# A change to a kernel

A Trainium2 kernel in Tile. Each change is traced through the code before it is run; then its result is given, and at the end why.

## The inputs

The reference program's inputs, by name, type and shape:

~~~text
x: float32 [4, 1024, 512]
ctx_768: float32 [4, 1024, 384]
L0_xattn_Wq: float32 [512, 1024]
L0_xattn_Wk: float32 [384, 1024]
L0_xattn_Wv: float32 [384, 1024]
L0_xattn_Wo: float32 [1024, 512]
L0_xattn_bo: float32 [512]
L0_xattn_gamma: float32 [512]
L0_xattn_beta: float32 [512]
L1_xattn_norm_w: float32 [512]
L1_xattn_wq: float32 [512, 512]
L1_xattn_wkv: float32 [384, 1024]
L1_xattn_wout: float32 [512, 512]
~~~

## The kernel

This version passes the check below. Lines that stand in the diff are not repeated here, as marked.

~~~python
# ... lines 1 to 3 stand in the diff
import concourse.tile as tile
from concourse import mybir
from concourse._compat import with_exitstack
from concourse.masks import make_identity
F32 = mybir.dt.float32
AF = mybir.ActivationFunctionType
ALU = mybir.AluOpType
AX = mybir.AxisListType
P = 128
S = 1024
NT = S // P
DQ = 512
NQ = DQ // P
DC = 384
NC_ = DC // P
H = 16
HD0 = 64
INNER = H * HD0
# ... lines 22 to 45 stand in the diff
    for i, n in enumerate(("gamma", "beta", "norm_w")):
        nc.scalar.dma_start(cols[:, i, :], a[n])
    bo = const.tile([P, DQ], F32, name="bo")
    nc.scalar.dma_start(bo, a["bo"].partition_broadcast(P))
    cos = const.tile([P, NT, HD1], F32, name="cos")
# ... lines 51 to 234 stand in the diff
            nc.vector.tensor_mul(heads(t1), heads(pp), spread(c_))
            nc.vector.tensor_mul(heads(t2)[:, :, :, :hd], heads(pp)[:, :, :, hd:], spread(s_[:, :, :hd]))
# ... lines 237 to 243 stand in the diff
            nc.gpsimd.tensor_scalar_max(sm, ss, EPS_L2 * EPS_L2)
            ri = sb.tile([P, nh], F32, tag="ri", bufs=2, name=f"{name}_r{t0}")
            rsqrt(ri, sm)
            nc.gpsimd.tensor_mul(
                t2.rearrange("p (h d) -> p h d", d=HD1),
# ... lines 249 to 254 stand in the diff
                    nc.tensor.transpose(
                        pt[:, (g * TH + i) * P : (g * TH + i + 1) * P],
# ... lines 257 to 342 stand in the diff
    emb = np.concatenate([freqs, freqs], axis=-1)
    cos, sin = np.cos(emb).astype(np.float32), np.sin(emb).astype(np.float32)
    sin[:, : HD1 // 2] *= -1
    return [np.ascontiguousarray(v.reshape(NT, P, HD1).transpose(1, 0, 2)) for v in (cos, sin)]
def kernel(**inputs):
    import concourse.bacc as bacc
    from concourse.bass_utils import run_bass_kernel_spmd as run
    def by_feature(v):
        return np.ascontiguousarray(np.asarray(v).reshape(NQ, P).T)
    L0, L1 = "L0_xattn_", "L1_xattn_"
    given = {n: np.ascontiguousarray(inputs[n]) for n in ("x", "ctx_768")}
    given |= {n: np.ascontiguousarray(inputs[L0 + n]) for n in ("Wq", "Wk", "Wv", "Wo", "bo")}
    given |= {n: by_feature(inputs[L0 + n]) for n in ("gamma", "beta")}
    given |= {n: np.ascontiguousarray(inputs[L1 + n]) for n in ("wq", "wkv", "wout")}
    given["norm_w"] = by_feature(inputs[L1 + "norm_w"])
    given["cos"], given["sin"] = _rope_tables()
    nc = bacc.Bacc("TRN2", target_bir_lowering=False, num_devices=1)
    arrays = {f"in_{n}_dram": v for n, v in given.items()}
    aps = {n: nc.dram_tensor(f"in_{n}_dram", v.shape, F32, kind="ExternalInput").ap() for n, v in given.items()}
    out = nc.dram_tensor("out_0_dram", given["x"].shape, F32, kind="ExternalOutput").ap()
    with tile.TileContext(nc) as tc:
        xattn_kernel(tc, aps, out)
    r = run(nc, [arrays], core_ids=[0])
    return r.results[0]["out_0_dram"]
~~~

## The check

Each version is built for the chip and then run in the instruction-level simulator with its race detector on. The run must end, and the outputs must be finite and agree with the reference within bounds. A version can fail by a data race, a semaphore race, a deadlock, NaN or inf, wrong values, a read of memory that it has not written, or a refusal by the build. The simulator fills memory that was never written with NaN and refuses most reads of bytes that still belong to an earlier tile. Tile gives a tile its slot at its first write; tiles of one tag take their slots in the order in which the code first writes them, while other ready work may be reordered; a deadlock over slots is found when the kernel is built.

## Change 1, to the kernel above

~~~diff
--- before.py
+++ after.py
@@ -1,3 +1,4 @@
+from collections import deque
 from contextlib import ExitStack
 import numpy as np
 import concourse.bass as bass
@@ -22,24 +23,53 @@
 NPAIR = INNER // P
 HD1 = 32
 NGRP = DQ // P
+FH = DQ // 2
 EPS = 1e-5
 EPS_L2 = 1e-12
+class Units:
+    def __init__(self):
+        self.todo = deque()
+        self.owed = 0.0
+    def add(self, units):
+        self.todo.extend(units)
+    def total(self):
+        return sum(c for c, _ in self.todo)
+    def fill(self, us):
+        self.owed += us
+        while self.todo and self.owed > 0:
+            c, f = self.todo.popleft()
+            f()
+            self.owed -= c
+        if not self.todo:
+            self.owed = min(self.owed, 0.0)
+    def drain(self):
+        while self.todo:
+            self.todo.popleft()[1]()
+        self.owed = 0.0
 @with_exitstack
 def xattn_kernel(ctx: ExitStack, tc: tile.TileContext, a: dict, out: bass.AP):
     nc = tc.nc
     x, c = a["x"], a["ctx_768"]
     B = x.shape[0]
     const = ctx.enter_context(tc.tile_pool(name="const", bufs=1))
-    wts = ctx.enter_context(tc.tile_pool(name="wts", bufs=1))
     sb = ctx.enter_context(tc.tile_pool(name="sb", bufs=2))
     ps_s = ctx.enter_context(tc.tile_pool(name="ps_s", bufs=2, space=bass.MemoryType.PSUM))
-    ps_1 = ctx.enter_context(tc.tile_pool(name="ps_1", bufs=4, space=bass.MemoryType.PSUM))
+    ps_t = ctx.enter_context(tc.tile_pool(name="ps_t", bufs=2, space=bass.MemoryType.PSUM))
+    ps_f = ctx.enter_context(tc.tile_pool(name="ps_f", bufs=2, space=bass.MemoryType.PSUM))
+    ctx.enter_context(tc.manual_schedule())
     def bank(name):
-        return ps_1.tile([P, 512], F32, tag="bank", name=name)
+        return ps_f.tile([P, 512], F32, tag="f", name=name)
+    def tbank(name):
+        return ps_t.tile([P, 512], F32, tag="t", name=name)
+    turn = [0]
+    def evac(dst, src):
+        turn[0] ^= 1
+        if turn[0]:
+            nc.scalar.copy(dst, src)
+        else:
+            nc.vector.tensor_copy(dst, src)
     ident = const.tile([P, P], F32, name="ident")
     make_identity(nc, ident)
-    ones = const.tile([P, HD0], F32, name="ones")
-    nc.gpsimd.memset(ones, 1.0)
     nhalf = const.tile([P, 16], F32, name="nhalf")
     nc.gpsimd.memset(nhalf, -0.5)
     cols = const.tile([P, 3, NQ], F32, name="cols")
@@ -51,184 +81,287 @@
     nc.scalar.dma_start(cos, a["cos"])
     sin = const.tile([P, NT, HD1], F32, name="sin")
     nc.scalar.dma_start(sin, a["sin"])
-    wkv = wts.tile([P, NC_, 2 * DQ], F32, name="wkv")
-    wq1 = wts.tile([P, NQ, DQ], F32, name="wq1")
-    wo0 = wts.tile([P, NPAIR, DQ], F32, name="wo0")
-    wo1 = wts.tile([P, NGRP, DQ], F32, name="wo1")
-    def load_resident():
-        nc.scalar.dma_start(wo0, a["Wo"].rearrange("(n p) m -> p n m", p=P))
-        nc.scalar.dma_start(wkv, a["wkv"].rearrange("(n p) m -> p n m", p=P))
-        nc.scalar.dma_start(wq1, a["wq"].rearrange("(n p) m -> p n m", p=P))
-        nc.scalar.dma_start(wo1, a["wout"].rearrange("(n p) m -> p n m", p=P))
     def rsqrt(o, v):
         nc.gpsimd.tensor_tensor(o, v, nhalf[:, : v.shape[1]], ALU.pow)
-    def project_T(dst, w, src, nk, name):
-        for h in range(2):
-            pp = bank(f"{name}_{h}")
-            for k in range(nk):
-                nc.tensor.matmul(pp, w[:, k, :], src[h][:, k, :], start=k == 0, stop=k == nk - 1)
-            nc.any.tensor_copy(dst[:, h * 512 : (h + 1) * 512], pp)
-    def add_projection(xt, lhs, w, t, n, name):
-        pp = bank(name)
-        for i in range(n):
-            nc.tensor.matmul(pp, lhs[i][:, t * P : (t + 1) * P], w[:, i, :], start=i == 0, stop=i == n - 1)
-        nc.vector.tensor_add(xt, xt, pp)
-    def load_batch(b):
-        xt = []
-        ct = []
-        for h in range(2):
+    def context_units(b, ct):
+        raws = {}
+        def load(h):
             for t in range(4 * h, 4 * h + 4):
-                xt.append(sb.tile([P, DQ], F32, tag="x", bufs=8, name=f"x_{b}_{t}"))
-                nc.sync.dma_start(xt[t], x[b, t * P : (t + 1) * P, :])
-            raw = sb.tile([P, 4, DC], F32, tag="wide", bufs=3, name=f"c_{b}_{h}")
-            nc.sync.dma_start(raw, c[b, h * 512 : (h + 1) * 512, :].rearrange("(t p) d -> p t d", p=P))
-            cT = sb.tile([P, NC_, 512], F32, tag="ctxT", bufs=2, name=f"cT_{b}_{h}")
-            for k in range(NC_):
-                pp = bank(f"ptc_{b}_{h}_{k}")
-                for t in range(4):
-                    nc.tensor.transpose(pp[:, t * P : (t + 1) * P], raw[:, t, k * P : (k + 1) * P], ident)
-                nc.any.tensor_copy(cT[:, k, :], pp)
-            ct.append(cT)
-        return xt, ct
-    def norm_T(xt, b, layer):
+                raws[t] = sb.tile([P, DC], F32, tag="row", bufs=5, name=f"c_{b}_{t}")
+                nc.sync.dma_start(raws[t], c[b, t * P : (t + 1) * P, :])
+        def turn_over(h, k):
+            if k == 0:
+                ct.append(sb.tile([P, NC_, 512], F32, tag="ctxT", bufs=2, name=f"cT_{b}_{h}"))
+            pp = bank(f"ptc_{b}_{h}_{k}")
+            for t in range(4):
+                nc.tensor.transpose(pp[:, t * P : (t + 1) * P], raws[4 * h + t][:, k * P : (k + 1) * P], ident)
+            evac(ct[h][:, k, :], pp)
         res = []
         for h in range(2):
-            xh = sb.tile([P, 4, DQ], F32, tag="wide", bufs=3, name=f"xh{layer}_{b}_{h}")
+            res.append((0.0, lambda h=h: load(h)))
+            res += [(0.45, lambda h=h, k=k: turn_over(h, k)) for k in range(NC_)]
+        return res
+    def norm_units(b, layer, hT, rows):
+        got = {}
+        def stats(h):
+            src = rows(h)
             rs = sb.tile([P, 4], F32, tag="rs", bufs=2, name=f"rs{layer}_{b}_{h}")
+            xn = []
             if layer == 0:
                 mv = sb.tile([P, 4, 2], F32, tag="mv", bufs=2, name=f"mv_{b}_{h}")
                 for t in range(4):
                     st = sb.tile([P, 6], F32, tag="st", bufs=2, name=f"st_{b}_{h}_{t}")
-                    nc.vector.bn_stats(st, xt[4 * h + t])
+                    nc.vector.bn_stats(st, src[t])
                     nc.vector.bn_aggr(mv[:, t, :], st)
                 ve = sb.tile([P, 4], F32, tag="ve", bufs=2, name=f"ve_{b}_{h}")
                 nc.gpsimd.tensor_scalar(ve, mv[:, :, 1], 1.0, EPS, ALU.mult, ALU.add)
                 rsqrt(rs, ve)
                 for t in range(4):
                     nc.vector.tensor_scalar(
-                        xh[:, t, :], xt[4 * h + t], mv[:, t, 0:1], rs[:, t : t + 1], ALU.subtract, ALU.mult
+                        src[t], src[t], mv[:, t, 0:1], rs[:, t : t + 1], ALU.subtract, ALU.mult
                     )
-                    nc.gpsimd.tensor_add(xt[4 * h + t], xt[4 * h + t], bo)
+                xn = src
             else:
                 ss = sb.tile([P, 4], F32, tag="ve", bufs=2, name=f"ss_{b}_{h}")
                 for t in range(4):
-                    nc.scalar.activation(xh[:, t, :], xt[4 * h + t], AF.Square, accum_out=ss[:, t : t + 1])
+                    xn.append(sb.tile([P, DQ], F32, tag="row", bufs=5, name=f"xn_{b}_{h}_{t}"))
+                    nc.scalar.activation(xn[t], src[t], AF.Square, accum_out=ss[:, t : t + 1])
                 ms = sb.tile([P, 4], F32, tag="ms", bufs=2, name=f"ms_{b}_{h}")
                 nc.gpsimd.tensor_scalar(ms, ss, 1.0 / DQ, EPS, ALU.mult, ALU.add)
                 rsqrt(rs, ms)
                 for t in range(4):
-                    nc.vector.tensor_scalar_mul(xh[:, t, :], xt[4 * h + t], rs[:, t : t + 1])
-            hT = sb.tile([P, NQ, 512], F32, tag="hT", bufs=2, name=f"hT{layer}_{b}_{h}")
-            for k in range(NQ):
-                pp = bank(f"pth{layer}_{b}_{h}_{k}")
-                for t in range(4):
-                    nc.tensor.transpose(pp[:, t * P : (t + 1) * P], xh[:, t, k * P : (k + 1) * P], ident)
-                if layer == 0:
-                    nc.scalar.activation(
-                        hT[:, k, :], pp, AF.Identity, bias=cols[:, 1, k : k + 1], scale=cols[:, 0, k : k + 1]
-                    )
-                else:
-                    nc.vector.tensor_scalar_mul(hT[:, k, :], pp, cols[:, 2, k : k + 1])
-            res.append(hT)
-        return res
-    def load_pair_weights(b, p):
+                    nc.vector.tensor_scalar_mul(xn[t], src[t], rs[:, t : t + 1])
+            got[h] = xn
+        def turn_over(h, k):
+            if k == 0:
+                hT.append(sb.tile([P, NQ, 512], F32, tag="hT", bufs=2, name=f"hT{layer}_{b}_{h}"))
+            pp = bank(f"pth{layer}_{b}_{h}_{k}")
+            for t in range(4):
+                nc.tensor.transpose(pp[:, t * P : (t + 1) * P], got[h][t][:, k * P : (k + 1) * P], ident)
+            if layer == 0:
+                nc.scalar.activation(
+                    hT[h][:, k, :], pp, AF.Identity, bias=cols[:, 1, k : k + 1], scale=cols[:, 0, k : k + 1]
+                )
+            else:
+                nc.vector.tensor_scalar_mul(hT[h][:, k, :], pp, cols[:, 2, k : k + 1])
+        return [
+            [(0.0, lambda h=h: stats(h))] + [(0.45, lambda h=h, k=k: turn_over(h, k)) for k in range(NQ)]
+            for h in range(2)
+        ]
+    def load_rows(b):
+        def rows(h):
+            res = []
+            for t in range(4 * h, 4 * h + 4):
+                r = sb.tile([P, DQ], F32, tag="row", bufs=5, name=f"xr_{b}_{t}")
+                nc.sync.dma_start(r, x[b, t * P : (t + 1) * P, :])
+                res.append(r)
+            return res
+        return rows
+    def load_x(b, xt):
+        for t in range(NT):
+            xt.append(sb.tile([P, DQ], F32, tag="x", bufs=8, name=f"x_{b}_{t}"))
+            nc.sync.dma_start(xt[t], x[b, t * P : (t + 1) * P, :])
+            nc.gpsimd.tensor_add(xt[t], xt[t], bo)
+    def add_units(xt, lhs, w, name, cs, then=None):
+        n = len(cs)
+        def one(t, i, pp=[None]):
+            if i == 0:
+                pp[0] = bank(f"{name}_{t}")
+            nc.tensor.matmul(
+                pp[0], lhs(cs[i])[:, t * P : (t + 1) * P], w(cs[i]), start=i == 0, stop=i == n - 1
+            )
+            if i == n - 1:
+                nc.vector.tensor_add(xt[t], xt[t], pp[0])
+                if then is not None:
+                    then(t)
+        return [[(0.86, lambda t=t, i=i: one(t, i)) for i in range(n)] for t in range(NT)]
+    def pair_load(b, p):
         w = sb.tile([P, NQ + 2 * NC_, P], F32, tag="wpair", bufs=2, name=f"w_{b}_{p}")
         f = slice(p * P, (p + 1) * P)
         nc.sync.dma_start(w[:, :NQ, :], a["Wq"][:, f].rearrange("(n p) m -> p n m", p=P))
         nc.sync.dma_start(w[:, NQ : NQ + NC_, :], a["Wk"][:, f].rearrange("(n p) m -> p n m", p=P))
         nc.sync.dma_start(w[:, NQ + NC_ :, :], a["Wv"][:, f].rearrange("(n p) m -> p n m", p=P))
         return w
-    QB = 256
-    def pair0(b, p, hT, ct):
-        w = load_pair_weights(b, p)
+    def pair_units(b, p, w, hT, ct, res):
         n = f"{b}_{p}"
-        kT = sb.tile([P, S], F32, tag="qk", bufs=5, name=f"kT0_{n}")
-        project_T(kT, w[:, NQ : NQ + NC_, :], ct, NC_, f"pk0_{n}")
-        v = sb.tile([P, NT, P], F32, tag="v", bufs=2, name=f"v0_{n}")
-        for h in range(2):
-            pp = bank(f"pv0_{n}_{h}")
-            for t in range(4):
-                for k in range(NC_):
+        def project(what, src, w0, nk, h, k, st={}):
+            if h == 0 and k == 0:
+                res[what] = sb.tile([P, S], F32, tag="qk", bufs=6, name=f"{what}0_{n}")
+            if k == 0:
+                st["pp"] = bank(f"p{what}0_{n}_{h}")
+            nc.tensor.matmul(st["pp"], w[:, w0 + k, :], src[h][:, k, :], start=k == 0, stop=k == nk - 1)
+            if k == nk - 1:
+                evac(res[what][:, h * 512 : (h + 1) * 512], st["pp"])
+        def values(h, t, st={}):
+            if h == 0 and t == 0:
+                res["v"] = sb.tile([P, NT, P], F32, tag="v", bufs=2, name=f"v0_{n}")
+            if t == 0:
+                st["pp"] = bank(f"pv0_{n}_{h}")
+            for k in range(NC_):
+                nc.tensor.matmul(
+                    st["pp"][:, t * P : (t + 1) * P],
+                    ct[h][:, k, t * P : (t + 1) * P],
+                    w[:, NQ + NC_ + k, :],
+                    start=k == 0,
+                    stop=k == NC_ - 1,
+                )
+            if t == 3:
+                evac(res["v"][:, 4 * h : 4 * h + 4, :].rearrange("p t f -> p (t f)"), st["pp"])
+        return (
+            [(0.86, lambda h=h, k=k: project("kT", ct, NQ, NC_, h, k)) for h in range(2) for k in range(NC_)]
+            + [(0.86, lambda h=h, k=k: project("qT", hT, 0, NQ, h, k)) for h in range(2) for k in range(NQ)]
+            + [(0.66, lambda h=h, t=t: values(h, t)) for h in range(2) for t in range(4)]
+        )
+    BQ = 2
+    r = [slice(j * HD0, (j + 1) * HD0) for j in range(2)]
+    class Attention0:
+        def __init__(self, b, units):
+            self.b, self.u = b, units
+            self.turned = None
+            self.blocks = deque()
+            self.e, self.rb, self.eT = {}, {}, {}
+        def scores(self, p, i, pr):
+            n = f"{self.b}_{p}_{i}"
+            sc = [ps_s.tile([P, S], F32, tag="s", name=f"s0_{n}_{j}") for j in range(2)]
+            for kb in range(2):
+                for j in range(2):
                     nc.tensor.matmul(
-                        pp[:, t * P : (t + 1) * P],
-                        ct[h][:, k, t * P : (t + 1) * P],
-                        w[:, NQ + NC_ + k, :],
-                        start=k == 0,
-                        stop=k == NC_ - 1,
+                        sc[j][:, kb * 512 : (kb + 1) * 512],
+                        pr["qT"][r[j], i * P : (i + 1) * P],
+                        pr["kT"][r[j], kb * 512 : (kb + 1) * 512],
+                        start=True,
+                        stop=True,
                     )
-            nc.any.tensor_copy(v[:, 4 * h : 4 * h + 4, :].rearrange("p t f -> p (t f)"), pp)
-        qT = sb.tile([P, S], F32, tag="qk", bufs=5, name=f"qT0_{n}")
-        project_T(qT, w[:, :NQ, :], hT, NQ, f"pq0_{n}")
-        vals = sb.tile([P, S], F32, tag="vals", bufs=5, name=f"vals0_{n}")
-        for qb in range(S // QB):
-            eT = [sb.tile([P, NT, QB], F32, tag="wide", bufs=3, name=f"eT_{n}_{qb}_{j}") for j in range(2)]
-            rT = bank(f"rT_{n}_{qb}")
-            for i in range(QB // P):
-                q0 = qb * QB + i * P
-                rb = sb.tile([P, P], F32, tag="rb", bufs=2, name=f"rb_{n}_{qb}_{i}")
-                sc = []
-                for j in range(2):
-                    sc.append(ps_s.tile([P, S], F32, tag="s", name=f"s0_{n}_{qb}_{i}_{j}"))
-                r = [slice(j * HD0, (j + 1) * HD0) for j in range(2)]
-                for kb in range(2):
-                    for j in range(2):
-                        nc.tensor.matmul(
-                            sc[j][:, kb * 512 : (kb + 1) * 512],
-                            qT[r[j], q0 : q0 + P],
-                            kT[r[j], kb * 512 : (kb + 1) * 512],
-                            start=True,
-                            stop=True,
-                        )
-                for j in range(2):
-                    m = sb.tile([P, 1], F32, tag="m", bufs=4, name=f"m_{n}_{qb}_{i}_{j}")
-                    nc.vector.tensor_reduce(m, sc[j], AX.X, ALU.max, negate=True)
-                    e = sb.tile([P, S], F32, tag="e", bufs=3, name=f"e0_{n}_{qb}_{i}_{j}")
-                    l = sb.tile([P, 1], F32, tag="l", bufs=4, name=f"l_{n}_{qb}_{i}_{j}")
-                    nc.scalar.activation(e, sc[j], AF.Exp, bias=m, accum_out=l)
-                    li = sb.tile([P, 1], F32, tag="li", bufs=4, name=f"li_{n}_{qb}_{i}_{j}")
-                    nc.vector.reciprocal(li, l)
-                    nc.gpsimd.tensor_scalar(rb[:, r[j]], ones, li, HD0**-0.5, ALU.mult, ALU.mult)
-                    for g in range(2):
-                        pp = bank(f"pe_{n}_{qb}_{i}_{j}_{g}")
-                        for k in range(4):
-                            nc.tensor.transpose(
-                                pp[:, k * P : (k + 1) * P], e[:, (4 * g + k) * P : (4 * g + k + 1) * P], ident
-                            )
-                        to = eT[j][:, 4 * g : 4 * g + 4, i * P : (i + 1) * P]
-                        of = pp.rearrange("p (k q) -> p k q", q=P)
-                        if g == 0:
-                            nc.vector.tensor_copy(to, of)
-                        else:
-                            nc.scalar.copy(to, of)
-                nc.tensor.transpose(rT[:, i * P : (i + 1) * P], rb, ident)
-            rs = sb.tile([P, QB], F32, tag="rTs", bufs=2, name=f"rTs_{n}_{qb}")
-            nc.scalar.copy(rs, rT[:, :QB])
-            av = bank(f"av_{n}_{qb}")
+            return sc
+        def step(self, p, i, pr, us):
+            n = f"{self.b}_{p}_{i}"
+            sc = self.scores(p, i, pr)
+            m = sb.tile([P, 2], F32, tag="m", bufs=3, name=f"m_{n}")
+            l = sb.tile([P, 2], F32, tag="l", bufs=3, name=f"l_{n}")
+            li = sb.tile([P, 2], F32, tag="li", bufs=3, name=f"li_{n}")
+            e = [sb.tile([P, S], F32, tag="e", bufs=4, name=f"e0_{n}_{j}") for j in range(2)]
+            def top(j):
+                nc.vector.tensor_reduce(m[:, j : j + 1], sc[j], AX.X, ALU.max, negate=True)
+            def exp(j):
+                nc.scalar.activation(e[j], sc[j], AF.Exp, bias=m[:, j : j + 1], accum_out=l[:, j : j + 1])
+            top(0)
+            self.turn_over(0, 0)
+            self.turn_over(0, 1)
+            exp(0)
+            top(1)
+            self.u.fill(us * 0.4)
+            self.turn_over(1, 0)
+            exp(1)
+            self.u.fill(us * 0.4)
+            self.turn_over(1, 1)
+            whole = bool(self.blocks)
+            self.turned_over()
+            self.u.fill(us * 0.2)
+            if whole:
+                self.product()
+            nc.vector.reciprocal(li, l)
+            rb = sb.tile([P, P], F32, tag="rb", bufs=4, name=f"rb_{n}")
+            nc.gpsimd.tensor_scalar(
+                rb.rearrange("p (j d) -> p j d", j=2),
+                li.unsqueeze(2).to_broadcast([P, 2, HD0]),
+                HD0**-0.5,
+                0.0,
+                ALU.mult,
+                ALU.add,
+            )
+            self.turned = (p, i, pr, e, rb)
+        def turn_over(self, j, g):
+            if self.turned is None:
+                return
+            p, i, pr, e, rb = self.turned
+            key = (p, i // BQ)
+            if (j, g) == (0, 0) and i % BQ == 0:
+                self.eT[key] = [
+                    sb.tile([P, NT, BQ * P], F32, tag="big", bufs=4, name=f"eT_{self.b}_{p}_{i}_{jj}")
+                    for jj in range(2)
+                ]
+                self.rb[key] = []
+            if (j, g) == (0, 0):
+                self.rb[key].append(rb)
+            pp = tbank(f"pe_{self.b}_{p}_{i}_{j}_{g}")
+            for k in range(4):
+                nc.tensor.transpose(
+                    pp[:, k * P : (k + 1) * P], e[j][:, (4 * g + k) * P : (4 * g + k + 1) * P], ident
+                )
+            i0 = i % BQ
+            to = self.eT[key][j][:, 4 * g : 4 * g + 4, i0 * P : (i0 + 1) * P]
+            of = pp.rearrange("p (k q) -> p k q", q=P)
+            if g == 0:
+                nc.scalar.copy(to, of)
+            else:
+                nc.vector.tensor_copy(to, of)
+        def turned_over(self):
+            if self.turned is not None:
+                p, i, pr, _, _ = self.turned
+                if i % BQ == BQ - 1:
+                    self.blocks.append((p, i // BQ, pr))
+                self.turned = None
+        def product(self):
+            p, q, pr = self.blocks.popleft()
+            n = f"{self.b}_{p}_{q}"
+            eT = self.eT.pop((p, q))
+            W = BQ * P
+            rT = tbank(f"rT_{n}")
+            for k, rb in enumerate(self.rb.pop((p, q))):
+                nc.tensor.transpose(rT[:, k * P : (k + 1) * P], rb, ident)
+            rs = sb.tile([P, W], F32, tag="rTs", bufs=2, name=f"rTs_{n}")
+            nc.scalar.copy(rs, rT[:, :W])
+            av = bank(f"av_{n}")
             for k in range(NT):
                 for j in range(2):
-                    nc.tensor.matmul(av[r[j], :QB], v[:, k, r[j]], eT[j][:, k, :], start=k == 0, stop=k == NT - 1)
-            nc.vector.tensor_mul(vals[:, qb * QB : (qb + 1) * QB], av[:, :QB], rs)
-        return vals
+                    nc.tensor.matmul(
+                        av[r[j], :W], pr["v"][:, k, r[j]], eT[j][:, k, :], start=k == 0, stop=k == NT - 1
+                    )
+            if q == 0:
+                pr["vals"] = sb.tile([P, S], F32, tag="vals", bufs=6, name=f"vals0_{self.b}_{p}")
+            nc.vector.tensor_mul(pr["vals"][:, q * W : (q + 1) * W], av[:, :W], rs)
+        def finish(self):
+            for j in range(2):
+                for g in range(2):
+                    self.turn_over(j, g)
+                    self.u.fill(0.9)
+            self.turned_over()
+            while self.blocks:
+                self.u.fill(1.8)
+                self.product()
     TH = 2
-    FH = DQ // 2
-    def rotated_T(dst, src, nk, w, half, name):
-        for t0 in range(0, NT, TH):
-            pp = bank(f"{name}_p{t0}")
-            for i in range(TH):
-                t = t0 + i
-                for k in range(nk):
-                    nc.tensor.matmul(
-                        pp[:, i * FH : (i + 1) * FH],
-                        src[t // 4][:, k, (t % 4) * P : (t % 4 + 1) * P],
-                        w[:, k, half * FH : (half + 1) * FH],
-                        start=k == 0,
-                        stop=k == nk - 1,
-                    )
-            hd = HD1 // 2
-            def heads(ap):
-                return ap.rearrange("p (t h d) -> p t h d", t=TH, d=HD1)
-            def spread(ap):
-                return ap.unsqueeze(2).to_broadcast([P, TH, FH // HD1, ap.shape[2]])
+    def half_load(half):
+        f0, f1 = half * FH, (half + 1) * FH
+        wk = sb.tile([P, NC_, 2, FH], F32, tag="wkv", bufs=1, name=f"wkv_{half}")
+        for i in range(2):
+            nc.sync.dma_start(
+                wk[:, :, i, :], a["wkv"][:, i * DQ + f0 : i * DQ + f1].rearrange("(n p) m -> p n m", p=P)
+            )
+        wq = sb.tile([P, NQ, FH], F32, tag="wpair", bufs=2, name=f"wq1_{half}")
+        nc.sync.dma_start(wq, a["wq"][:, f0:f1].rearrange("(n p) m -> p n m", p=P))
+        return wk, wq
+    def rotated_units(dst, src, nk, w, name):
+        hd, nh = HD1 // 2, TH * FH // HD1
+        tiles = {}
+        def heads(ap):
+            return ap.rearrange("p (t h d) -> p t h d", t=TH, d=HD1)
+        def spread(ap):
+            return ap.unsqueeze(2).to_broadcast([P, TH, FH // HD1, ap.shape[2]])
+        def project(t0, i):
+            if i == 0:
+                tiles[t0] = [bank(f"{name}_p{t0}")]
+            pp = tiles[t0][0]
+            t = t0 + i
+            for k in range(nk):
+                nc.tensor.matmul(
+                    pp[:, i * FH : (i + 1) * FH],
+                    src[t // 4][:, k, (t % 4) * P : (t % 4 + 1) * P],
+                    w(k),
+                    start=k == 0,
+                    stop=k == nk - 1,
+                )
+            if i < TH - 1:
+                return
             c_, s_ = cos[:, t0 : t0 + TH, :], sin[:, t0 : t0 + TH, :]
             t1 = sb.tile([P, TH * FH], F32, tag="t1", bufs=2, name=f"{name}_a{t0}")
             t2 = sb.tile([P, TH * FH], F32, tag="t2", bufs=2, name=f"{name}_b{t0}")
@@ -237,7 +370,9 @@
             nc.vector.tensor_mul(heads(t2)[:, :, :, hd:], heads(pp)[:, :, :, :hd], spread(s_[:, :, hd:]))
             nc.gpsimd.tensor_add(t1, t1, t2)
             nc.gpsimd.tensor_mul(t2, t1, t1)
-            nh = TH * FH // HD1
+            tiles[t0] = [t1, t2]
+        def lengths(t0):
+            t1, t2 = tiles[t0]
             ss = sb.tile([P, nh], F32, tag="ss", bufs=2, name=f"{name}_s{t0}")
             nc.vector.tensor_reduce(ss, t2.rearrange("p (h d) -> p h d", d=HD1), AX.X, ALU.add)
             sm = sb.tile([P, nh], F32, tag="sm", bufs=2, name=f"{name}_m{t0}")
@@ -249,6 +384,10 @@
                 t1.rearrange("p (h d) -> p h d", d=HD1),
                 ri.unsqueeze(2).to_broadcast([P, nh, HD1]),
             )
+        def turn_over(t0):
+            if t0 == 0:
+                dst.extend(sb.tile([P, S], F32, tag="qk", bufs=6, name=f"{name}_{g}") for g in range(2))
+            t2 = tiles.pop(t0)[1]
             pt = bank(f"{name}_t{t0}")
             for g in range(2):
                 for i in range(TH):
@@ -257,86 +396,231 @@
                         t2[:, i * FH + g * P : i * FH + (g + 1) * P],
                         ident,
                     )
+            nc.scalar.copy(dst[0][:, t0 * P : (t0 + TH) * P], pt[:, : TH * P])
+            nc.vector.tensor_copy(dst[1][:, t0 * P : (t0 + TH) * P], pt[:, TH * P :])
+        cost = 0.44 * nk
+        res = []
+        for t0 in range(0, NT + TH, TH):
+            if t0 < NT:
+                res.append((cost, lambda t0=t0: project(t0, 0)))
+            if t0 > 0:
+                res.append((0.0, lambda t0=t0: lengths(t0 - TH)))
+            if t0 < NT:
+                res.append((cost, lambda t0=t0: project(t0, 1)))
+            if t0 > 0:
+                res.append((0.45, lambda t0=t0: turn_over(t0 - TH)))
+        return res
+    def value_units(b, half, wk, ct, v):
+        def one(t0, i, st={}):
+            if t0 == 0 and i == 0:
+                for g in range(2):
+                    v.append(
+                        sb.tile([P, NT, 4, 2, HD1], F32, tag="big", bufs=4, name=f"v1_{b}_{half}_{g}")
+                    )
+                    nc.gpsimd.memset(v[g][:, :, :, 1, :], 1.0)
+            if i == 0:
+                st["pp"] = bank(f"pv1_{b}_{half}_{t0}")
+            t = t0 + i
+            for k in range(NC_):
+                nc.tensor.matmul(
+                    st["pp"][:, i * FH : (i + 1) * FH],
+                    ct[t // 4][:, k, (t % 4) * P : (t % 4 + 1) * P],
+                    wk[:, k, 1, :],
+                    start=k == 0,
+                    stop=k == NC_ - 1,
+                )
+            if i == TH - 1:
+                pv = st["pp"].rearrange("p (t g h d) -> p g t h d", t=TH, g=2, d=HD1)
+                nc.scalar.copy(v[0][:, t0 : t0 + TH, :, 0, :], pv[:, 0])
+                nc.vector.tensor_copy(v[1][:, t0 : t0 + TH, :, 0, :], pv[:, 1])
+        return [(1.3, lambda t0=t0, i=i: one(t0, i)) for t0 in range(0, NT, TH) for i in range(TH)]
+    class Attention1:
+        def __init__(self, b, units):
+            self.b, self.u = b, units
+            self.last = None
+            self.av = None
+        def step(self, half, g, qb, k, kT, qT, v, res, us):
+            n = f"{self.b}_{half}_{g}_{qb}_{k}"
+            sc = [ps_s.tile([P, 2, 512], F32, tag="s", name=f"s1_{n}_{u}") for u in range(2)]
+            for j in range(4):
+                rr = slice(j * HD1, (j + 1) * HD1)
+                nc.tensor.matmul(
+                    sc[j // 2][:, j % 2, :],
+                    kT[g][rr, k * P : (k + 1) * P],
+                    qT[g][rr, qb * 512 : (qb + 1) * 512],
+                    start=True,
+                    stop=True,
+                )
+            es = []
+            for u in range(2):
+                e = sb.tile([P, 2, 512], F32, tag="e", bufs=4, name=f"e1_{n}_{u}")
+                nc.scalar.activation(e, sc[u], AF.Exp, scale=float(np.sqrt(np.float32(HD1))))
+                es.append(e)
+            self.product()
+            self.u.fill(us)
+            self.last = (half, g, qb, k, v, es, res)
+        def product(self):
+            if self.last is None:
+                return
+            half, g, qb, k, v, es, res = self.last
+            n = f"{self.b}_{half}_{g}_{qb}"
+            if k == 0:
+                self.av = [tbank(f"av1_{n}_{u}") for u in range(2)]
+            for j in range(4):
+                u, rr = j // 2, slice(j % 2 * 2 * HD1, (j % 2 + 1) * 2 * HD1)
+                nc.tensor.matmul(
+                    self.av[u][rr, :],
+                    v[g][:, k, j].rearrange("p c d -> p (c d)"),
+                    es[u][:, j % 2, :],
+                    start=k == 0,
+                    stop=k == NT - 1,
+                )
+            if k == NT - 1:
+                self.divide(half, g, qb, res)
+            self.last = None
+        def divide(self, half, g, qb, res):
+            n = f"{self.b}_{half}_{g}_{qb}"
+            if qb == 0:
+                res.append(sb.tile([P, S], F32, tag="vals", bufs=6, name=f"o1_{self.b}_{half}_{g}"))
+            o = res[-1]
+            got = []
+            for u in range(2):
+                s = sb.tile([P, 512], F32, tag="avs", bufs=2, name=f"avs_{n}_{u}")
+                if u == 0:
+                    nc.vector.tensor_copy(s, self.av[u])
+                else:
+                    nc.scalar.copy(s, self.av[u])
+                got.append(s)
+            rc = [sb.tile([P, 512], F32, tag="rc", bufs=2, name=f"rc_{n}_{u}") for u in range(2)]
+            for j in range(4):
+                u, r0 = j // 2, j % 2 * 2 * HD1
+                nc.vector.reciprocal(rc[u][r0 : r0 + HD1], got[u][r0 + HD1 : r0 + 2 * HD1])
+            for j in range(4):
+                u, r0 = j // 2, j % 2 * 2 * HD1
+                nc.gpsimd.tensor_mul(
+                    o[j * HD1 : (j + 1) * HD1, qb * 512 : (qb + 1) * 512],
+                    got[u][r0 : r0 + HD1],
+                    rc[u][r0 : r0 + HD1],
+                )
+    def wo_load(src, i, name):
+        w = sb.tile([P, 2, DQ], F32, tag="wo", bufs=2, name=name)
+        nc.sync.dma_start(w, src[i * 2 * P : (i + 1) * 2 * P, :].rearrange("(n p) m -> p n m", p=P))
+        return w
+    def flat(lists):
+        return [u for lst in lists for u in lst]
+    def prepare_units(b):
+        st = {"ct": [], "hT": [], "pairs": [{} for _ in range(NPAIR)]}
+        def load():
+            st["w"] = pair_load(b, 0)
+        def first():
+            return pair_units(b, 0, st["w"], st["hT"], st["ct"], st["pairs"][0])
+        norms = norm_units(b, 0, st["hT"], load_rows(b))
+        units = [(0.0, load)] + context_units(b, st["ct"]) + flat(norms)
+        return st, units, first
+    work = Units()
+    st, units, first = prepare_units(0)
+    work.add(units)
+    work.drain()
+    work.add(first())
+    work.drain()
+    tail = []
+    for b in range(B):
+        ct, hT, pairs = st["ct"], st["hT"], st["pairs"]
+        xt = []
+        att = Attention0(b, work)
+        w = {}
+        wo = {}
+        for p in range(NPAIR):
+            if p + 1 < NPAIR:
+                w[p + 1] = pair_load(b, p + 1)
+                proj = pair_units(b, p + 1, w[p + 1], hT, ct, pairs[p + 1])
+            else:
+                proj = []
+                wk, wq = half_load(0)
+                kT = []
+                proj = rotated_units(kT, ct, NC_, lambda k, wk=wk: wk[:, k, 0, :], f"k1_{b}_0")
+            other = []
+            if p < 2:
+                other = tail[p * len(tail) // 2 : (p + 1) * len(tail) // 2]
+            elif p % 2 == 0:
+                if p == 2:
+                    load_x(b, xt)
+                i = p // 2 - 1
+                wo[i] = wo_load(a["Wo"], i, f"wo0_{b}_{i}")
+                outs = add_units(
+                    xt,
+                    lambda n: pairs[n]["vals"],
+                    lambda n, i=i: wo[i][:, n % 2, :],
+                    f"po0_{b}_{i}",
+                    (p - 2, p - 1),
+                )
+                other = flat(outs[:4])
+            else:
+                other = flat(outs[4:])
+            work.add(proj)
+            left = sum(c for c, _ in other)
+            for i in range(NT):
+                if i == 2:
+                    work.add(other)
+                    left = 0.0
+                att.step(p, i, pairs[p], (work.total() + left) / (NT - i))
+            work.drain()
+        wo[3] = wo_load(a["Wo"], 3, f"wo0_{b}_3")
+        wo1 = [wo_load(a["wout"], i, f"wo1_{b}_{i}") for i in range(2)]
+        outs = add_units(
+            xt, lambda n: pairs[n]["vals"], lambda n: wo[3][:, n % 2, :], f"po0_{b}_3", (6, 7)
+        )
+        att.finish()
+        xnT = []
+        norms = norm_units(b, 1, xnT, lambda h: xt[4 * h : 4 * h + 4])
+        v, qT = [], []
+        values = value_units(b, 0, wk, ct, v)
+        work.add(flat(outs[:4]))
+        work.add(norms[0][:1])
+        work.add(flat(outs[4:]))
+        work.add(norms[0][1:] + norms[1][:1])
+        work.add(values[:4])
+        work.add(norms[1][1:])
+        work.add(rotated_units(qT, xnT, NQ, lambda k: wq[:, k, :], f"q1_{b}_0"))
+        work.add(values[4:])
+        work.drain()
+        att1 = Attention1(b, work)
+        o = []
+        first = None
+        for half in range(2):
+            if half == 0:
+                wk1, wq1 = half_load(1)
+                kT1, qT1, v1 = [], [], []
+                work.add(rotated_units(kT1, ct, NC_, lambda k: wk1[:, k, 0, :], f"k1_{b}_1"))
+                work.add(value_units(b, 1, wk1, ct, v1))
+                work.add(rotated_units(qT1, xnT, NQ, lambda k: wq1[:, k, :], f"q1_{b}_1"))
+            elif b + 1 < B:
+                st, units, first = prepare_units(b + 1)
+                work.add(units)
+            n = 0
             for g in range(2):
-                nc.any.tensor_copy(dst[g][:, t0 * P : (t0 + TH) * P], pt[:, g * TH * P : (g + 1) * TH * P])
-    def half1(b, half, ct, xnT):
-        n = f"{b}_{half}"
-        kT = [sb.tile([P, S], F32, tag="qk", bufs=5, name=f"kT1_{n}_{g}") for g in range(2)]
-        rotated_T(kT, ct, NC_, wkv, half, f"k1_{n}")
-        v = [sb.tile([P, NT, 4, 2, HD1], F32, tag="v", bufs=2, name=f"v1_{n}_{g}") for g in range(2)]
-        for g in range(2):
-            nc.gpsimd.memset(v[g][:, :, :, 1, :], 1.0)
-        for t0 in range(0, NT, TH):
-            pp = bank(f"pv1_{n}_{t0}")
-            for i in range(TH):
-                t = t0 + i
-                for k in range(NC_):
-                    nc.tensor.matmul(
-                        pp[:, i * FH : (i + 1) * FH],
-                        ct[t // 4][:, k, (t % 4) * P : (t % 4 + 1) * P],
-                        wkv[:, k, DQ + half * FH : DQ + (half + 1) * FH],
-                        start=k == 0,
-                        stop=k == NC_ - 1,
-                    )
-            for g in range(2):
-                nc.any.tensor_copy(
-                    v[g][:, t0 : t0 + TH, :, 0, :],
-                    pp.rearrange("p (t g h d) -> p g t h d", t=TH, g=2, d=HD1)[:, g],
-                )
-        qT = [sb.tile([P, S], F32, tag="qk", bufs=5, name=f"qT1_{n}_{g}") for g in range(2)]
-        rotated_T(qT, xnT, NQ, wq1, half, f"q1_{n}")
-        res = []
-        for g in range(2):
-            o = sb.tile([P, S], F32, tag="vals", bufs=5, name=f"o1_{n}_{g}")
-            for qb in range(2):
-                q = slice(qb * 512, (qb + 1) * 512)
-                av = [bank(f"av1_{n}_{g}_{qb}_{u}") for u in range(2)]
-                for k in range(NT):
-                    es = []
-                    sc = [ps_s.tile([P, 2, 512], F32, tag="s", name=f"s1_{n}_{g}_{qb}_{k}_{u}") for u in range(2)]
-                    for j in range(4):
-                        r = slice(j * HD1, (j + 1) * HD1)
-                        nc.tensor.matmul(
-                            sc[j // 2][:, j % 2, :],
-                            kT[g][r, k * P : (k + 1) * P],
-                            qT[g][r, q],
-                            start=True,
-                            stop=True,
-                        )
-                    for u in range(2):
-                        e = sb.tile([P, 2, 512], F32, tag="e", bufs=3, name=f"e1_{n}_{g}_{qb}_{k}_{u}")
-                        nc.scalar.activation(e, sc[u], AF.Exp, scale=float(np.sqrt(np.float32(HD1))))
-                        es.append(e)
-                    for j in range(4):
-                        u, r = j // 2, slice(j % 2 * 2 * HD1, (j % 2 + 1) * 2 * HD1)
-                        nc.tensor.matmul(
-                            av[u][r, :],
-                            v[g][:, k, j].rearrange("p c d -> p (c d)"),
-                            es[u][:, j % 2, :],
-                            start=k == 0,
-                            stop=k == NT - 1,
-                        )
-                for j in range(4):
-                    u, r0 = j // 2, j % 2 * 2 * HD1
-                    rc = sb.tile([P, 512], F32, tag="t1", bufs=2, name=f"rc_{n}_{g}_{qb}_{j}")
-                    nc.vector.reciprocal(rc[r0 : r0 + HD1], av[u][r0 + HD1 : r0 + 2 * HD1, :])
-                    nc.vector.tensor_mul(o[j * HD1 : (j + 1) * HD1, q], av[u][r0 : r0 + HD1, :], rc[r0 : r0 + HD1])
-            res.append(o)
-        return res
-    for b in range(B):
-        xt, ct = load_batch(b)
-        hT = norm_T(xt, b, 0)
-        for h in range(2):
-            vals = [pair0(b, p, hT, ct) for p in range(4 * h, 4 * h + 4)]
-            if b == 0 and h == 0:
-                load_resident()
-            for t in range(NT):
-                add_projection(xt[t], vals, wo0[:, 4 * h : 4 * h + 4, :], t, 4, f"po0_{b}_{h}_{t}")
-        xnT = norm_T(xt, b, 1)
-        o = half1(b, 0, ct, xnT) + half1(b, 1, ct, xnT)
-        for t in range(NT):
-            add_projection(xt[t], o, wo1, t, NGRP, f"po1_{b}_{t}")
-            nc.sync.dma_start(out[b, t * P : (t + 1) * P, :], xt[t])
+                for qb in range(2):
+                    for k in range(NT):
+                        if n == 8 and first is not None:
+                            work.drain()
+                            work.add(first())
+                        att1.step(half, g, qb, k, kT, qT, v, o, work.total() / (32 - n))
+                        n += 1
+            work.drain()
+            kT, qT, v = kT1, qT1, v1
+        att1.product()
+        tail = flat(
+            add_units(
+                xt,
+                lambda n, o=o: o[n],
+                lambda n, wo1=wo1: wo1[n // 2][:, n % 2, :],
+                f"po1_{b}",
+                (0, 1, 2, 3),
+                then=lambda t, b=b, xt=xt: nc.sync.dma_start(out[b, t * P : (t + 1) * P, :], xt[t]),
+            )
+        )
+    work.add(tail)
+    work.drain()
 def _rope_tables():
     inv_freq = 1.0 / 10000.0 ** (np.arange(0, HD1, 2, dtype=np.float32) / HD1)
     freqs = np.einsum("i,j->ij", np.arange(S, dtype=np.float32), inv_freq)
~~~

### Trace

1. The hunks, in order.
- Imports and `Units`: `deque` and a paced FIFO of (cost, closure).
- Pools: `wts` goes. PSUM becomes `ps_s` 2, `ps_t` 2, `ps_f` 2. `manual_schedule()` is entered; `bank`, `tbank`, `evac` are set up.
- Loads and norms become units: tags `row` 5, `ctxT` 2, `hT` 2, `x` 8.
- `add_units`, `pair_load`, `pair_units`: `wpair` 2, `qk` 6, `v` 2.
- `Attention0`: `e` 4, `big` 4, `rb` 4, `m`/`l`/`li` 3, `vals` 6.
- `half_load`, `rotated_units`, `value_units`, `Attention1`: `wkv` 1, `t1`/`t2` 2, `avs`/`rc` 2.
- `wo_load`: `wo` 2. The driver loop is rewritten and defers each batch's `tail` to the next.

2. PSUM space. An `s` tile is 4 KiB, two banks, so `ps_s` takes 4; `ps_t` takes 2 and `ps_f` 2. The sum is 8, exactly the banks the Trainium skill gives under PSUM.

3. SBUF space in bytes per partition, small tiles rounded up to 32.
- const: 512+64+64+2048+1024+1024 = 4736.
- row 10240, ctxT 12288, hT 16384, x 16384, wpair 10240: running 70272.
- qk 24576, v 8192, e 16384, big 32768, rb 2048, rTs 2048, vals 24576: 180864.
- wkv 6144, t1+t2 8192, avs+rc 8192, wo 8192: 211584.
- rs, mv, st, ve, ms 320; m, l, li 288; ss, sm, ri 384: 212576.

The Trainium skill's SBUF page puts the usable part near 208 KiB, or 212992. That leaves only a few hundred bytes: very tight, but it fits on the printed allocations.

4. `qk`: can eight long tiles meet in six slots? Half 0 holds `k1_b_0` (2) and `q1_b_0` (2). Its work adds `k1_b_1` (2), then `q1_b_1` (2). The first `q1_b_1` write follows all of k1 (8×1.32+4×0.45 = 12.36), the values (8×1.3 = 10.4) and four projections (4×1.76 = 7.04): 29.8 of 38.64 units. At about 1.21 per step this falls near n = 24. Group 0 is last read at n = 15, so its K and Q slots are free: live are two group-1 tiles, two `k1_b_1` and two `q1_b_1`, exactly six. Slots come from a free pool, so either freed slot serves. In half 1 the next batch's pair 0 joins four tiles: six again.

5. `big`. Block 0 of a pair is allocated in step 1, and block 1 in step 3; `whole = bool(self.blocks)` delays block 0's product to the end of step 3. Block 2 is allocated in step 5, when block 0 is free, and block 1's product follows in that step. The peak is four. Later `v1` of both halves makes four, and the next batch's first `eT` comes after `att1.product()`.

6. `v`. Pair p's last product is in step (p+1, 1). Pair p+2's `v` is first written after 14 projections, 12.04 units, while two steps fill about 7.8 at most (p = 0, with tail). Its slot is therefore released by an already written product.

7. `vals` and `x`. During p = 0 and 1 the old `o1` tiles (4) plus two new `vals` make six; `work.drain()` ends the tail before p = 2's third. `load_x` is called at p == 2, after the old rows were stored. At p = 2 `other` is added at i == 2, after pair 1's last product in step 1, so `pairs[1]["vals"]` is complete in program order.

8. `row`, `hT`, `ctxT`. Each group of four rows is turned over before the next four are written: `norms[0][1:] + norms[1][:1]` keeps that in layer 1. The next batch's `ctxT` and `hT` begin in half 1, after half 0's drain consumed the last K, V and Q projections.

9. `wo`, two slots: `wo[3] = wo_load(...)` is followed by `wo1 = [wo_load(...) for i in range(2)]` before any matmul reads `wo[3]`. So `wo1_1` has to wait for readers written later. Is that a cycle? The waiting DMA sits on the sync queue. The readers, `po0_b_3`, need `wo[3]` (issued earlier on that queue), pairs 6 and 7, the last block of pair 7 from `att.finish()`, and `xt`, loaded at p = 2. None needs a later sync DMA; the next one is `half_load(1)`, after the drain. The waiting engine therefore holds nothing the matmul engine needs. A manual schedule that insists on one global order would stall here, and its rule is not printed; with order kept per engine it resolves.

10. PSUM slots. Only one unit accumulates in `f` at a time, and `product` needs one more: two. In layer 1 `av` holds both `t` banks and the work units use only `bank`. The next `av` follows `divide`'s copies. `s` pairs are freed by the exps of the preceding step.

11. Accumulation flags. In `values`, each t starts and finishes its own columns before the next `start`, which clears bits but no data. `av[r[j]]` groups lie in disjoint 64-row halves, hence separate quadrants; `av1` likewise. Shared-bank copies by ScalarE and VectorE, such as `pt`, are ordered by Tile's bank tracking.

12. Values. `rb` puts `li_j * HD0**-0.5` over 64 columns, and its transpose is the row scale of head j. `l` has both columns written before `reciprocal(li, l)`. `bo` is now added to a separate load of x, so the norm still sees raw x. `pt[:, : TH * P]` is group 0. In `divide`, all 128 rows of `av1` are written, since `memset(v[g][:, :, :, 1, :], 1.0)` supplies the sum rows.

13. Operand legality. GpSimd's new `tensor_mul` reads `avs` and `rc` in SBUF, so PSUM is avoided; its output starts at another 32-partition boundary for j = 1 to 3, two inputs sharing one start. The Trainium skill describes cores owning 16 partitions but does not say that such a shift is refused. VectorE's reciprocal has one tensor input, so the mixed-quadrant hazard does not arise.

14. Closures. Deferred lambdas bind `t`, `i`, `h`, `k`, `o`, `xt`, `wo1` by default arguments; those left late, such as `pairs`, `wo` and `wq`, run before rebinding because of the drains. `first` is None in half 0, and in half 1 n == 8 drains the preparation first.

15. Weighing. No race, uninitialised read or wrong index was found. The riskiest access is the third `wo` load; the slot is returned by `work.drain()` issuing `po0_b_3`, which depends on nothing behind that DMA. The build's treatment of the manual order and the tight byte margin remain the doubts. The forecast is a pass, with deadlock as the leading alternative.

Verdict before the run: it passes the check (chance of passing: 66 in 100).

### Result

The version passed the check. It also gave the right result on a Trainium2 chip.

## Why change 1 passed

A near version deadlocked:

~~~text
DeadlockException: Deadlock detected!
Tile xn_0_1_1_4507 (needed by I-4508, InstActivation from kernel.py::128) is waiting for a slot of tag 'row' of pool 'sb' (bufs=5); all of that tag's slots are held by xn_0_0_0_4472, xn_0_0_1_4474, xn_0_0_2_4476, xn_0_0_3_4478, xn_0_1_0_4505.
Tile pth1_0_0_2_4533 (needed by I-4534, InstMatmult from kernel.py::140) is waiting for a slot of tag 'f' of pool 'ps_f' (bufs=2); all of that tag's slots are held by pth1_0_0_0_4521, pth1_0_0_1_4527.
Tile wkv_1_4732 (needed by I-4733, InstDMACopy from kernel.py::336) is waiting for a slot of tag 'wkv' of pool 'sb' (bufs=1); all of that tag's slots are held by wkv_0_3806.
[cut]
~~~

From that version to this one:

~~~diff
--- before.py
+++ after.py
@@ -255,7 +255,8 @@
             self.u.fill(us * 0.4)
             self.turn_over(1, 1)
+            whole = bool(self.blocks)
             self.turned_over()
             self.u.fill(us * 0.2)
-            if len(self.blocks) > 1:
+            if whole:
                 self.product()
             nc.vector.reciprocal(li, l)
@@ -337,5 +338,5 @@
                 wk[:, :, i, :], a["wkv"][:, i * DQ + f0 : i * DQ + f1].rearrange("(n p) m -> p n m", p=P)
             )
-        wq = sb.tile([P, NQ, FH], F32, tag="wq1", bufs=1, name=f"wq1_{half}")
+        wq = sb.tile([P, NQ, FH], F32, tag="wpair", bufs=2, name=f"wq1_{half}")
         nc.sync.dma_start(wq, a["wq"][:, f0:f1].rearrange("(n p) m -> p n m", p=P))
         return wk, wq
@@ -485,5 +486,5 @@
             got = []
             for u in range(2):
-                s = sb.tile([P, 512], F32, tag=f"t{u + 1}", bufs=2, name=f"avs_{n}_{u}")
+                s = sb.tile([P, 512], F32, tag="avs", bufs=2, name=f"avs_{n}_{u}")
                 if u == 0:
                     nc.vector.tensor_copy(s, self.av[u])
@@ -557,9 +558,11 @@
             else:
                 other = flat(outs[4:])
-            work.add(proj[: len(proj) // 3])
-            work.add(other)
-            work.add(proj[len(proj) // 3 :])
+            work.add(proj)
+            left = sum(c for c, _ in other)
             for i in range(NT):
-                att.step(p, i, pairs[p], work.total() / (NT - i))
+                if i == 2:
+                    work.add(other)
+                    left = 0.0
+                att.step(p, i, pairs[p], (work.total() + left) / (NT - i))
             work.drain()
         wo[3] = wo_load(a["Wo"], 3, f"wo0_{b}_3")
@@ -576,5 +579,5 @@
         work.add(norms[0][:1])
         work.add(flat(outs[4:]))
-        work.add(norms[1][:1] + norms[0][1:])
+        work.add(norms[0][1:] + norms[1][:1])
         work.add(values[:4])
         work.add(norms[1][1:])
~~~

The deciding place is tag "row" with `bufs=5` in layer 1. `stats(h)` writes four `xn` tiles, and each `turn_over(h, k)` transposes a column block of all four, so none is free before k = 3. `work.add(norms[0][1:] + norms[1][:1])` issues all four turn-overs of half 0 before half 1's `stats`.

The near version wrote `work.add(norms[1][:1] + norms[0][1:])`. Its message shows the result: `xn_0_0_0` to `xn_0_0_3` and `xn_0_1_0` fill the five slots, and I-4508, the Square into `xn_0_1_1`, waits. Half 1's `rs` needs that Square, so its `nc.vector.tensor_scalar_mul(xn[t], src[t], rs[:, t : t + 1])` waits too. Likely behind these on VectorE, a strict FIFO in the Trainium skill's PSUM page, stand the `hT` copies that would empty `pth1_0_0_0` and `pth1_0_0_1`. Both "f" banks stay held, `pth1_0_0_2` waits, and half 0's rows are never released. The wait of `wkv_1` on `wkv_0` is likely only downstream: `values[4:]`, queued later, still reads `wkv_0`.

The rule comes from the code and the message: neither a tile's last reader nor an instruction that this reader depends on may be queued, on an in-order engine, behind one that waits, directly or through others, for that tile's slot.

The trace in hindsight. The forecast was right. Step 8 decided it: it quotes `norms[0][1:] + norms[1][:1]` and says that four rows are turned over before the next four, which is the order the near version broke. It does not count four plus four against five slots or follow the reverse order.

Recounted: 212576 bytes, 38.64 units with the first `q1_b_1` write after 29.8, and 7.8 units in two steps against 12.04 all hold.

Step 15 rates the `wo1_1` load riskiest; the message points to "row" instead. Steps 9 and 15 rested on the unprinted rule of `manual_schedule()`. The result settles that doubt for this order, the byte margin, and step 13's shifted GpSimd output, accepted and right on the chip.

To carry over. When work is cut into hand-ordered units, count for each small tag the tiles live when the next group is first written, and check that neither the readers freeing them nor the copies those readers need are queued, on an in-order engine, behind that write or behind anything that waits for it.
